# A change to a kernel

A Trainium2 kernel in raw Bass. Each change is traced through the code before it is run; then its result is given, and at the end why.

## The inputs

The reference program's inputs, by name, type and shape:

~~~text
x: float32 [64, 256, 256]
ctx_768: float32 [64, 120, 192]
L0_xattn_Wq: float32 [256, 256]
L0_xattn_Wk: float32 [192, 256]
L0_xattn_Wv: float32 [192, 256]
L0_xattn_Wo: float32 [256, 256]
L0_xattn_bo: float32 [256]
L0_ffn_ln1_g: float32 [256]
L0_ffn_ln1_b: float32 [256]
L0_ffn_w1: float32 [1024, 256]
L0_ffn_b1: float32 [1024]
L0_ffn_ln2_g: float32 [1024]
L0_ffn_ln2_b: float32 [1024]
L0_ffn_w2: float32 [256, 1024]
L0_ffn_b2: float32 [256]
~~~

## The kernel

This version passes the check below. Parts that the changes do not touch are left out, as marked.

~~~python
from contextlib import ExitStack
import numpy as np
import concourse.bass as bass
from concourse import mybir
P = 128
ALU = mybir.AluOpType
ACT = mybir.ActivationFunctionType
AX = mybir.AxisListType
F32 = mybir.dt.float32
F16 = mybir.dt.float16
BF16 = mybir.dt.bfloat16
HEADS = 8
LN_EPS = 1e-5
QMAX = 127.0
CLIP = 1e-5
MAGIC = 12582912.0
HALF_ONE = 1536.0
SUM_SCALE = 1.0 / 64.0
MAGIC_H = MAGIC + float(0x6600)
def live(b, n):
    return not isinstance(b, int) or 0 <= b < n
# ... lines 22 to 24 left out
def steps(eng, first, last, skew_first, skew_last, body, unroll=2, aside={}):
# ... lines 26 to 37 left out
def xattn_ffn(nc, KV, x, x_t, ctx_t_in, wq, wk, wv, wo, bo, ln1_g, ln1_b, w1, b1, ln2_g, ln2_b, w2, b2, out):
    NB, ROWS, D = x.shape
    KP = ctx_t_in.shape[3]
    F = w1.shape[2]
    T = ROWS // P
    C = D // P
    FC = F // P
# ... lines 45 to 52 left out
    with ExitStack() as ctx:
        def sb(name, shape, dt=F32, scope=ctx):
            return scope.enter_context(nc.sbuf_tensor(name, shape, dt))
        def sem(name):
            return ctx.enter_context(nc.semaphore(name))
        banks = ctx.enter_context(nc.psum_tensor("banks", [P, 8, 512], F32))
        bank = [banks[:, n, :] for n in range(4)]
# ... lines 60 to 80 left out
        w2_t = sb("w2_t", [P, FC, D], BF16)
# ... lines 82 to 91 left out
        h_dq = sb("h_dq", [P, NB, T])
# ... lines 93 to 210 left out
        w2_sum = sb("w2_sum", [P, D], BF16)
        neg_one = sb("neg_one", [P, P], F16)
        g_sum = sb("g_sum", [P, 2, T])
        g_nm = sb("g_nm", [P, 2, T])
# ... lines 215 to 218 left out
        g_inv = sb("g_inv", [P, 2, T])
        g_qs = sb("g_qs", [P, 2, T])
# ... lines 221 to 235 left out
        gelu_done = sem("gelu_done")
        gnm_done = sem("gnm_done")
        ssq_done = sem("ssq_done")
        gve_done = sem("gve_done")
        gr_done = sem("gr_done")
        g_centred = sem("g_centred")
        g_affine = sem("g_affine")
        g_maxed = sem("g_maxed")
        floor_set = sem("floor_set")
        g_inverted = sem("g_inverted")
        gqs_done = sem("gqs_done")
        gdq_done = sem("gdq_done")
        gq_done = sem("gq_done")
        gt_ps = sem("gt_ps")
        gt_done = sem("gt_done")
        y2_ps = sem("y2_ps")
        out_done = sem("out_done")
# ... lines 253 to 258 stand in the diff
        last_out = sem("last_out")
        last_stored = sem("last_stored")
        w_abs = sb("w_abs", [P, 2, 2])
        w_inv = sb("w_inv", [P, 2])
        early_mem = ExitStack()
        x_in = sb("x_in", [P, 2, T, D], scope=early_mem)
        xt = sb("xt", [P, 2, C, ROWS], scope=early_mem)
        x_sq = sb("x_sq", [P, 2, T, D], BF16, scope=early_mem)
        x1_sq = sb("x1_sq", [P, 2, T, D], BF16, scope=early_mem)
        r_bc = sb("r_bc", [P, 2, ROWS], scope=early_mem)
        ctx_t = sb("ctx_t", [P, 2, 2, KP], scope=early_mem)
        w1_raw = sb("w1_raw", [P, C, F], scope=early_mem)
        w2_raw = sb("w2_raw", [P, FC, D], scope=early_mem)
        b1_cols = sb("b1_cols", [P, F // P], scope=early_mem)
        b1_part = sb("b1_part", [P, 3, F // P], BF16, scope=early_mem)
        wq_sb = sb("wq_sb", [P, C, D], scope=early_mem)
# ... lines 275 to 277 left out
        g2_bc = sb("g2_bc", [P, F], scope=ffn_mem)
        b2n_bc = sb("b2n_bc", [P, F], scope=ffn_mem)
        bias_st = sb("bias_st", [P, 2, P], BF16, scope=ffn_mem)
        g = sb("g", [P, 2, T, F], scope=ffn_mem)
        gn_low = sb("gn_low", [P, 2, T, F + 4], scope=ffn_mem)
# ... lines 283 to 286 left out
        v_sb = sb("v_sb", [KV, 4, D], scope=late_mem)
        o_raw = sb("o_raw", [P, 2, C, ROWS], scope=late_mem)
        late_mem.close()
        res = sb("res", [P, 4, T, D], scope=ffn_mem)
        g_t = sb("g_t", [P, T, FC, P], F16, scope=ffn_mem)
        g_t_last = sb("g_t_last", [P, T, FC, P], F16, scope=ffn_mem)
        g_dev = sb("g_dev", [P, T, F], BF16, scope=ffn_mem)
        gn_high = sb("gn_high", [P, 2, T, F + 4], scope=ffn_mem)
        gn_rows = [gn_low[:, 0, :, :], gn_low[:, 1, :, :], gn_high[:, 0, :, :], gn_high[:, 1, :, :]]
        gn = [a[:, :, 0:F] for a in gn_rows]
        gn_floor = [a[:, :, F:F + 1] for a in gn_rows]
        gn_floored = [a[:, :, 0:F + 1] for a in gn_rows]
        gn_half = [a.bitcast(F16) for a in gn_rows]
        gt_p = banks[:, 0:T, :].bitcast(F16).rearrange("p t (f n) -> p t f n", n=P)
        gt_words = banks[:, 0:T, :]
        y2_last = [bank[3][:, 0:D], pair_a[:, 0, 0:D]]
        g_t_last_words = g_t_last[:, :, :, :].rearrange("p t f n -> p t (f n)").bitcast(F32)
        g_t_words = g_t[:, :, :, :].rearrange("p t f n -> p t (f n)").bitcast(F32)
        y2_p = bank[2].rearrange("p (t n) -> p t n", t=T)
        y2_tiles = [y2_p[:, t, :] for t in range(T)]
        biast_p = bank[3][:, 512 - P:512]
        u_p = [pair_a.rearrange("p a n -> p (a n)"), pair_b.rearrange("p a n -> p (a n)")]
# ... lines 309 to 315 left out
        with nc.Block() as block:
            @block.sync
            def _(sp):
                def load_rows():
                    for dst, src in ((g1_bc, ln1_g), (b1n_bc, ln1_b), (b2_bc, b2)):
                        sp.dma_start(dst[:, :], src.rearrange("(a n) -> a n", a=1).to_broadcast([P, D])).then_inc(rows_load, 16)
# ... lines 322 to 337 left out
                def load_last():
                    sp.dma_start(wo_sb[:, :, :], wo.rearrange("(c p) n -> p c n", p=P)).then_inc(s_load, 16)
                    sp.dma_start(bo_bc[:, :], bo.rearrange("(a n) -> a n", a=1).to_broadcast([P, D])).then_inc(s_load, 16)
                def load_gains():
                    sp.wait_ge(x_ssq, NB * T)
                    for dst, src in ((g2_bc, ln2_g), (b2n_bc, ln2_b)):
                        sp.wait_ge(kvq_ps, NB)
                        sp.dma_start(dst[:, :], src.rearrange("(a n) -> a n", a=1).to_broadcast([P, F])).then_inc(gains_loaded, 16)
# ... lines 346 to 358 left out
                def attn(i, n):
# ... lines 360 to 374 left out
                    if live(b, NB) and not (isinstance(b, int) and b == 0):
                        after(sp, q_done, b - 1)
                        sp.wait_ge(r_stored[p], i * 8 + 16 + 8 * p)
                        sp.dma_start(r_bc[:, p, :], r_rows[b].rearrange("(a n) -> a n", a=1).to_broadcast([P, ROWS])).then_inc(r_loaded[p], 16)
# ... lines 379 to 403 left out
            def _(pool):
# ... lines 405 to 432 left out
                def round_weight(n):
                    m, raw = weight_part(n)
                    pool.wait_ge(mean_done, 2)
                    pool.tensor_scalar(raw, raw, w_inv[:, m:m + 1], MAGIC, ALU.mult, ALU.add).then_inc(w_rounded, 1)
# ... lines 437 to 442 left out
                def split_scales(m):
# ... lines 444 to 448 left out
                    pool.tensor_copy(bias_row[:, v, :, 0:3], h_inv[:, v, :].unsqueeze(3).to_broadcast([P, n, T, 3])).then_inc(split_chain, 1)
# ... lines 450 to 452 left out
                    pool.tensor_copy(bias_row[:, v, :, 3:5], h_res[:, v, :].unsqueeze(3).to_broadcast([P, n, T, 2])).then_inc(split_chain, 1)
# ... lines 454 to 461 left out
                def add_bo(b, r):
                    pool.wait_ge(xr_loaded[r], (b - r) * 4 + 16)
                    pool.tensor_tensor(xr[:, r, :, :], xr[:, r, :, :], bo_bc[:, :].unsqueeze(1).to_broadcast([P, T, D]),
                                       ALU.add).then_inc(xr_done, 1)
                def add_b2(b, r):
                    pool.wait_ge(h_centred, b + 1)
                    pool.tensor_tensor(xr[:, r, :, :], xr[:, r, :, :], b2_bc[:, :].unsqueeze(1).to_broadcast([P, T, D]),
                                       ALU.add).then_inc(b2_done, 1)
# ... lines 470 to 477 left out
                def scale_rows(b, m):
                    after(pool, h_affine, b - 1)
                    pool.wait_ge(x1_ssq, b * T + T)
                    pool.tensor_tensor(f_ve[:, m, :], f_ssq[:, m, :], var_mul[:, :], ALU.mult).then_inc(f_ve_done, 1)
                    pool.wait_ge(f_ve_done, 2 * b + 1)
                    pool.tensor_tensor(f_ve[:, m, :], f_ve[:, m, :], var_add[:, :], ALU.add).then_inc(f_ve_done, 1)
                    pool.wait_ge(f_ve_done, 2 * b + 2)
                    pool.tensor_tensor(f_r[:, m, :], f_ve[:, m, :], neg_half[:, 0:T], ALU.pow).then_inc(f_r_done, 1)
                def attn(i, n):
# ... lines 487 to 491 left out
                    if live(b, NB):
                        pool.wait_ge(x_ssq, b * T + T)
                        pool.tensor_tensor(x_var[:, q, :], x_dev[:, q, :], inv_d3[:, :], ALU.mult).then_inc(r_chain, 1)
                        pool.wait_ge(r_chain, b * 2 + 1)
                        pool.tensor_tensor(x_ve[:, q, :], x_var[:, q, :], eps_t[:, :], ALU.add).then_inc(r_chain, 1)
# ... lines 497 to 514 left out
                def store(b, r):
                    pool.wait_ge(out_done, b * T + T)
                    pool.dma_start(out[b].rearrange("(t p) n -> p t n", p=P), res[:, r, :, :],
                                   accum_op=ALU.add).then_inc(stored[r], 16)
                def out_scale(b, r):
                    pool.tensor_tensor(g_dq[:, r, :], g_max[:, r, :], w_out[:, 0:1].to_broadcast([P, T]),
                                       ALU.mult).then_inc(gdq_done, 1)
                def quantise_rows(t, r):
                    p = r % 2
                    pool.tensor_scalar(gn[r][:, t, :], gn[r][:, t, :], g_qs[:, p, t:t + 1], MAGIC_H,
                                       ALU.mult, ALU.add).then_inc(gq_done, 1)
                def ffn(j, n):
# ... lines 527 to 529 left out
                    if live(b, NB):
                        if live(j, NB):
                            pool.wait_ge(g_affine, j * T + T)
                        pool.wait_ge(gqs_done, b + 1)
                        if isinstance(j, int) and j == 1:
                            pool.wait_ge(w_out_done, 1)
                        out_scale(b, r3)
# ... lines 537 to 539 left out
                    if live(b, NB):
                        after(pool, g_affine, j * T)
# ... lines 542 to 544 left out
                    if live(b, NB):
                        store(b, r)
# ... lines 547 to 562 left out
                quantise(NB - 2, 2)
                add_b2(NB - 1, 3)
                ffn(2, 2)
                quantise(NB - 1, 3)
                for r in range(4):
# ... lines 568 to 585 stand in the diff
            def _(dve):
                dve.memset(ones[:, :], 1.0).then_inc(s_const, 1)
                dve.memset(neg_one[:, :], -HALF_ONE).then_inc(s_const, 1)
                dve.memset(sum_sel[:, :, :], 0.0).then_inc(s_sel, 1)
                dve.memset(nm_part[:, :, :], 0.0).then_inc(s_sel, 1)
# ... lines 591 to 595 left out
                for c in range(C):
                    dve.scalar_tensor_tensor(out=wq_c[:, c, :], in0=bank[1][:, 0:D], scalar=-1.0 / D, in1=wq_sb[:, c, :],
                                             op0=ALU.mult, op1=ALU.add).then_inc(wq_centred, 1)
                dve.wait_ge(s_id, 2)
                dve.wait_ge(r_done, 1)
                dve.tensor_tensor(r_diag[:, :, :], ident_h[:, :].unsqueeze(2).to_broadcast([P, P, T]),
                                  x_r[:, 0, :].unsqueeze(1).to_broadcast([P, P, T]), ALU.mult).then_inc(r_spread, 1)
                dve.wait_ge(s_map, 5)
                dve.tensor_reduce(head_row[:, :], head_map[:, :, :, :], AX.XY, ALU.add).then_inc(s_head, 1)
                dve.tensor_reduce(part_sign[:, :], part_sel[:, :], AX.X, ALU.add).then_inc(s_head, 1)
                dve.tensor_reduce(block_row[:, :], head_map[:, :, :, :].rearrange("p c j b -> p b c j"), AX.XY, ALU.add).then_inc(s_head, 1)
                dve.wait_ge(s_head, 3)
                dve.tensor_copy(head_sel[:, :, :], head_row[:, :].unsqueeze(2).to_broadcast([P, C, KP])).then_inc(s_head, 1)
# ... lines 609 to 612 left out
                def mean_magnitude():
                    dve.wait_ge(mag_sum, 1)
                    dve.tensor_scalar(w_mean[:, :], bank[1][:, 0:2], 1.0 / (F * D), CLIP, ALU.mult, ALU.max).then_inc(mean_done, 1)
                    dve.wait_ge(mean_done, 1)
                    dve.reciprocal(w_inv[:, :], w_mean[:, :]).then_inc(mean_done, 1)
                    dve.tensor_scalar(w_out[:, :], w_mean[:, 1:2], 1.0 / QMAX, None, ALU.mult).then_inc(w_out_done, 1)
# ... lines 619 to 627 left out
                def invert_scales(n):
                    v = slice(SPLIT[n], SPLIT[n + 1])
                    if n == 2:
                        dve.wait_ge(hq_done, SPLIT[n + 1])
                        dve.tensor_scalar(h_dq[:, v, :], h_dq[:, v, :], w_mean[:, 0:1], None, ALU.mult).then_inc(scale_done, 1)
                    dve.wait_ge(scale_done, n + 1)
                    dve.reciprocal(h_inv[:, v, :], h_dq[:, v, :]).then_inc(scale_inv, 1)
                def split_last():
# ... lines 636 to 638 left out
                    dve.tensor_copy(bias_row[:, v, :, 0:3], h_inv[:, v, :].unsqueeze(3).to_broadcast([P, n, T, 3])).then_inc(last_split, 1)
# ... lines 640 to 642 left out
                    dve.tensor_copy(bias_row[:, v, :, 3:5], h_res[:, v, :].unsqueeze(3).to_broadcast([P, n, T, 2])).then_inc(last_split, 1)
# ... lines 644 to 655 left out
                def smallest(b, turned_maxima):
# ... lines 657 to 660 left out
                    dve.tensor_tensor(nm_t[:, :, :], nm_row[:, :].unsqueeze(1).to_broadcast([P, RB, 32]),
                                      block_sel[:, :].unsqueeze(2).to_broadcast([P, RB, 32]), ALU.mult).then_inc(nmt_done, 1)
                def attn(i, n):
# ... lines 664 to 678 left out
                    if live(b, NB):
                        dve.wait_ge(xr_done, b + 1)
                        dve.wait_ge(y_ps, b + 1)
                        dve.tensor_tensor(xr[:, r2, :, :], y_p, xr[:, r2, :, :], ALU.add).then_inc(x1_done, 1)
                    b = i - 1
                    if live(b, NB):
                        after(dve, spread_ps, b - 1)
                        dve.wait_ge(hi_done, b + 1)
                        dve.scalar_tensor_tensor(out=inv_part[:, q, :], in0=inv_hi[:, q, :], scalar=part_sign[:, 0:1],
                                                 in1=inv_sum[:, q, :], op0=ALU.mult, op1=ALU.add).then_inc(split_done, 1)
                    b = i - 3
                    if live(b, NB):
                        after(dve, hq_cast, b - 3)
                        dve.wait_ge(x1_ssq, b * T + T)
                        for t in range(T):
                            last = dve.scalar_tensor_tensor(out=h[:, r1, t, :], in0=xr[:, r1, t, :],
                                                            scalar=f_mean[:, q, t:t + 1], in1=g1_bc[:, :],
                                                            op0=ALU.subtract, op1=ALU.mult)
# ... lines 697 to 699 left out
                        for t in range(T):
                            last = dve.scalar_tensor_tensor(out=h[:, r1, t, :], in0=h[:, r1, t, :],
                                                            scalar=f_r[:, q, t:t + 1], in1=b1n_bc[:, :],
                                                            op0=ALU.mult, op1=ALU.add)
# ... lines 704 to 709 left out
                        dve.tensor_scalar(h_cl[:, q, :], h_max[:, q, :], CLIP, 1.0 / QMAX,
                                          ALU.max, ALU.mult).then_inc(h_clipped, 1)
# ... lines 712 to 714 left out
                    if live(b, NB):
                        after(dve, raw_ps, b - 1)
                        if isinstance(b, int) and b == 0:
# ... lines 718 to 721 left out
                        dve.tensor_tensor(q_t[:, p, :, :].rearrange("p m (t n) -> p m t n", t=T),
                                          q_p.rearrange("p m (t n) -> p m t n", t=T),
                                          r_bc[:, p, :].rearrange("p (n t) -> p t n", t=T).unsqueeze(1).to_broadcast([P, C, T, P]),
                                          ALU.mult).then_inc(q_done, 1)
                    b = i - 1
                    if live(b, NB):
# ... lines 728 to 730 left out
                        dve.tensor_tensor(o_t[:, q, :, :], spread_p, o_raw[:, q, :, :], ALU.mult).then_inc(on_done, 1)
                def invert_largest(j, n):
                    p = n % 2
                    after(dve, gqs_done, j - 1)
                    dve.wait_ge(g_maxed, j + 1)
                    dve.reciprocal(g_inv[:, p, :], g_max[:, n, :]).then_inc(g_inverted, 1)
                def centre(j, n):
# ... lines 738 to 747 stand in the diff
                def ffn(j, n, centred=False):
                    p = n % 2
                    if not centred:
                        centre(j, n)
                    dve.wait_ge(gr_done, j + 1)
                    for t in range(T):
                        dve.wait_ge(g_centred, j * T + t + 1)
                        dve.scalar_tensor_tensor(out=gn[n][:, t, :], in0=gn[n][:, t, :], scalar=g_r[:, p, t:t + 1],
                                                 in1=b2n_bc[:, :], op0=ALU.mult, op1=ALU.add).then_inc(g_affine, 1)
                    if isinstance(j, int) and j < 4:
                        dve.wait_ge(floor_set, j + 1)
                    after(dve, gdq_done, j - 3)
                    dve.wait_ge(g_affine, j * T + T)
                    dve.tensor_reduce(g_max[:, n, :], gn_floored[n], AX.X, ALU.max,
                                      apply_absolute_value=True).then_inc(g_maxed, 1)
                    if isinstance(j, int) and (j < 4 or j == NB - 1):
                        invert_largest(j, n)
                def add_y(b, r):
                    dve.wait_ge(xr_done, b + 1)
                    dve.wait_ge(y_ps, b + 1)
                    dve.tensor_tensor(xr[:, r, :, :], y_p, xr[:, r, :, :], ALU.add).then_inc(x1_done, 1)
# ... lines 769 to 773 left out
                def split(b, r):
# ... lines 775 to 777 left out
                    dve.scalar_tensor_tensor(out=inv_part[:, p, :], in0=inv_hi[:, p, :], scalar=part_sign[:, 0:1],
                                             in1=inv_sum[:, p, :], op0=ALU.mult, op1=ALU.add).then_inc(split_done, 1)
                def weigh(b, r):
# ... lines 781 to 784 left out
                    dve.tensor_tensor(o_t[:, p, :, :], spread_p, o_raw[:, p, :, :], ALU.mult).then_inc(on_done, 1)
                def statistics(b, r):
# ... lines 787 to 796 left out
                    dve.tensor_scalar(f_ve[:, p, :], f_mv[:, p, :, 1], 1.0 + LN_EPS, LN_EPS * LN_EPS,
                                      ALU.mult, ALU.add).then_inc(last_ve, 1)
                def centre_h(b, r, mean):
                    p = r % 2
                    dve.wait_ge(hq_cast, b - 3)
                    for t in range(T):
                        last = dve.scalar_tensor_tensor(out=h[:, r, t, :], in0=xr[:, r, t, :],
                                                        scalar=mean[t], in1=g1_bc[:, :],
                                                        op0=ALU.subtract, op1=ALU.mult)
                    last.then_inc(h_centred, 1)
                def affine_h(b, r):
# ... lines 808 to 810 left out
                    for t in range(T):
                        last = dve.scalar_tensor_tensor(out=h[:, r, t, :], in0=h[:, r, t, :],
                                                        scalar=f_r[:, p, t:t + 1], in1=b1n_bc[:, :],
                                                        op0=ALU.mult, op1=ALU.add)
# ... lines 815 to 820 left out
                    dve.tensor_scalar(h_cl[:, p, :], h_max[:, p, :], CLIP, 1.0 / QMAX,
                                      ALU.max, ALU.mult).then_inc(h_clipped, 1)
# ... lines 823 to 841 left out
                statistics(NB - 1, 3)
                centre_h(NB - 1, 3, [f_mv[:, 1, t, 0:1] for t in range(T)])
                ffn(2, 2)
                affine_h(NB - 1, 3)
                ffn(3, 3)
# ... lines 847 to 852 stand in the diff
                    dve.wait_ge(g_centred, (NB - 1) * T + t + 1)
                    dve.scalar_tensor_tensor(out=gn[3][:, t, :], in0=gn[3][:, t, :], scalar=g_r[:, 1, t:t + 1],
                                             in1=b2n_bc[:, :], op0=ALU.mult, op1=ALU.add).then_inc(g_affine, 1)
                dve.wait_ge(gdq_done, NB - 4)
                dve.wait_ge(gqs_done, NB - 2)
                dve.wait_ge(gq_done, (NB - 2) * T)
                for t in range(T):
                    dve.wait_ge(g_affine, (NB - 1) * T + t + 1)
                    dve.tensor_reduce(g_max[:, 3, t:t + 1], gn_floored[3][:, t, :], AX.X, ALU.max,
                                      apply_absolute_value=True).then_inc(last_max, 1)
                    dve.wait_ge(last_max, t + 1)
                    dve.reciprocal(g_inv[:, 1, t:t + 1], g_max[:, 3, t:t + 1]).then_inc(last_inv, 1)
# ... lines 865 to 871 stand in the diff
                dve.wait_ge(b2_done, NB)
                dve.wait_ge(stored[2], (NB - 4) * 4)
                dve.wait_ge(y2_ps, NB - 1)
                dve.wait_ge(gdq_done, NB)
                for t in range(T):
                    add_residual(NB - 2, t, 2, y2_tiles)
                dve.wait_ge(stored[3], (NB - 4) * 4)
                for t in range(T):
                    dve.wait_ge(last_y, t + 1)
                    add_residual(NB - 1, t, 3, y2_last)
            @block.scalar
            def _(act):
# ... lines 884 to 888 left out
                def place_weight(n):
                    m, part = n // 2, n % 2
                    raw, wt = ((w1_raw, w1_t), (w2_raw, w2_t))[m]
                    cols = slice(part * C * F // 2, (part + 1) * C * F // 2)
                    act.wait_ge(w_clamped, n + 1)
                    act.activation(wt[:, :, :].rearrange("p a n -> p (a n)")[:, cols],
                                   raw[:, :, :].rearrange("p a n -> p (a n)")[:, cols], ACT.Copy, bias=-MAGIC).then_inc(tern_done, 1)
                def magnitude(n):
                    m, part = n // 2, n % 2
                    raw, wt = ((w1_raw, w1_t), (w2_raw, w2_t))[m]
                    cols = slice(part * C * F // 2, (part + 1) * C * F // 2)
# ... lines 900 to 904 left out
                def scale_rows(n):
# ... lines 906 to 908 left out
                    act.activation(h_dq[:, v, :], h_dq[:, v, :], ACT.Copy, scale=w_mean[:, 0:1]).then_inc(scale_done, 1)
                aside[NB - 8] = lambda: scale_rows(0)
                aside[NB - 7] = lambda: scale_rows(1)
                def cast_rows(b, r):
                    act.wait_ge(hq_done, b + 1)
                    after(act, turned[r], (b - r) * 4)
                    act.activation(hq[:, r, :, :], h[:, r, :, :], ACT.Copy, bias=-MAGIC).then_inc(hq_cast, 1)
# ... lines 916 to 926 left out
                def copy_o(b, p):
                    after(act, on_done, b - 1)
                    act.wait_ge(o_ps, b + 1)
                    act.activation(o_raw[:, p, :, :], o_p, ACT.Copy).then_inc(o_done, 1)
                def high_half(b, p):
                    after(act, split_done, b - 1)
                    act.wait_ge(inv_done, b + 1)
                    act.activation(inv_hi[:, p, :], inv_sum[:, p, :], ACT.Copy).then_inc(hi_done, 1)
                def exponentials(b, p, banks_):
                    after(act, sum_ps, b - 1)
                    act.wait_ge(sc_ps, b + 1)
                    for j in banks_:
                        act.activation(probs[:, p, j, :, :], sc_p[0:KV, j, :, :], ACT.Exp, scale=SCALE).then_inc(probs_done, 1)
                def copy_keys_values(b, p, r):
# ... lines 941 to 943 left out
                    act.activation(k_t[:, p, :, :], k_p, ACT.Copy).then_inc(k_done, 1)
                    after(act, o_ps, b - 3)
                    act.activation(v_sb[:, r, :], v_p, ACT.Copy).then_inc(v_done, 1)
                def copy_first_scales():
                    act.wait_ge(r_spread_ps, 1)
                    act.activation(r_bc[:, 0, :], r_first_p, ACT.Copy).then_inc(r_first, 1)
                aside[-3] = copy_first_scales
                def attn(i, n):
# ... lines 952 to 954 left out
                    if isinstance(i, int) and i == 0:
# ... lines 956 to 961 left out
                    if live(b, NB):
                        after(act, r_chain, 2 * b - 3)
                        act.wait_ge(x_loaded[p], (b - p) * 8 + 16)
                        for t in range(T):
                            act.activation(x_sq[:, p, t, :], x_in[:, p, t, :], ACT.Copy,
                                           accum_out=x_sum[:, p, t:t + 1]).then_inc(x_summed, 1)
                        for t in range(T):
                            act.wait_ge(x_summed, b * T + t + 1)
                            act.activation(x_sq[:, p, t, :], x_in[:, p, t, :], ACT.Square, scale=-float(D),
                                           bias=x_sum[:, p, t:t + 1], accum_out=x_dev[:, p, t:t + 1]).then_inc(x_ssq, 1)
                    if isinstance(i, int) and i == NB - 1:
                        bias_turned(0, 0)
                    if live(i - 1, NB):
                        high_half(i - 1, q)
                    if live(i, NB) and not (isinstance(i, int) and i == 0):
# ... lines 977 to 989 stand in the diff
                    act.activation(g_nm[:, p, :], g_sum[:, p, :], ACT.Copy, scale=-1.0 / F).then_inc(gnm_done, 1)
                def deviations(b, p):
                    deviation(b, 0, p)
                    mean(b, p)
                    second_deviation(b, p)
                def second_deviation(b, p):
                    deviation(b, 1, p)
                    after(act, gr_done, b - 1)
                    act.wait_ge(ssq_done, b * T + T)
                    act.activation(g_ve[:, p, :], g_ssq[:, p, :], ACT.Copy, scale=1.0 / F ** 3, bias=LN_EPS).then_inc(gve_done, 1)
                def bias_turned(b, p):
                    act.wait_ge(bt_ps, b + 2)
                    after(act, u_ps, (b - 2) * T)
                    act.activation(bias_st[:, p, :], biast_p, ACT.Copy).then_inc(bt_done, 2)
                def quant_scale(b, r):
                    p = r % 2
                    after(act, gq_done, (b - 1) * T)
                    act.wait_ge(g_inverted, b + 1)
                    act.activation(g_qs[:, p, :], g_inv[:, p, :], ACT.Copy, scale=QMAX).then_inc(gqs_done, 1)
                def gelus_turned(b):
                    for t in range(T):
                        act.wait_ge(gt_ps, b * T + t + 1)
                        after(act, y2_ps, b)
                        act.activation(g_t_words[:, t, :], gt_words[:, t, :], ACT.Copy).then_inc(gt_done, 1)
                def residual(b, t, r):
                    act.wait_ge(y2_ps, b + 1)
                    act.wait_ge(gdq_done, b + 1)
                    if t == 0:
                        after(act, stored[r], (b - r) * 4)
                    act.activation(res[:, r, t, :], y2_p[:, t, :], ACT.Copy, scale=g_dq[:, r, t:t + 1]).then_inc(out_done, 1)
                def ffn(j, n):
                    q = 1 - n % 2
                    b = j + 1
                    if live(b, NB):
                        after(act, g_centred, j * T)
                        for t in range(T):
# ... lines 1026 to 1032 stand in the diff
                        for t in range(T):
                            residual(b, t, (n + 1) % 4)
                    b = j + 3
                    if n % 2 == 1 and live(b, NB):
                        bias_turned(b, n // 2)
                    b = j - 2
                    if live(b, NB):
                        gelus_turned(b)
                def copy_weight_sum():
                    act.wait_ge(w2s_ps, 1)
                    act.activation(w2_sum[:, :], w2s_p, ACT.Copy).then_inc(w2_summed, 1)
                aside[NB - 2] = copy_weight_sum
                steps(act, A0, NB, L0, L1, attn, 4, aside)
                act.activation(table[:, :], ones[:, 0:1], ACT.Gelu)
# ... lines 1047 to 1057 left out
                act.wait_ge(g_centred, T)
# ... lines 1059 to 1061 left out
                cast_rows(NB - 3, 1)
                quant_scale(0, 0)
                bias_turned(4, 0)
                ffn(2, 2)
                cast_rows(NB - 2, 2)
# ... lines 1067 to 1078 stand in the diff
                def strip(j):
                    return slice(32 * j, 32 * j + 32)
                pe.wait_ge(s_const, N_CONST)
                pe.wait_ge(wq_load, 16)
                for c in range(C):
                    last = pe.matmul(bank[1][:, 0:D], ones[:, :], wq_sb[:, c, :], start=(c == 0), stop=(c == C - 1))
# ... lines 1085 to 1099 left out
                def sum_weights():
# ... lines 1101 to 1104 left out
                    for f in range(FC):
                        last = pe.matmul(w2s_p, ident_b[:, :], w2_t[:, f, :], start=(f == 0), stop=(f == FC - 1))
                    last.then_inc(w2s_ps, 1)
                aside = {-2: row_maps, 0: last_loads, W_STEP + 12: sum_magnitudes}
                def rows_up(b, n):
                    pe.wait_ge(bt_done, b + 2 - n % 2)
                    if isinstance(b, int) and b < 6:
                        pe.wait_ge(turned[n], 16 * (b // 4) + 16)
                    for t in range(T):
                        after(pe, gelu_done, (b - 1) * T + t + 1)
                        for m in range(F // 512):
                            cols = slice(m * 512, (m + 1) * 512)
                            for c in range(C):
                                pe.matmul(u_p[t][:, cols], h_t[:, b, t * C + c, :], w1_t[:, c, cols],
                                          start=(c == 0), stop=False, skip_group_check=True)
                    for m in range(F // 512):
                        for t in range(T):
                            k = 32 * (T * (n % 2) + t)
                            cols = slice(m * 512, (m + 1) * 512)
                            last = pe.matmul(u_p[t][:, cols], bias_st[k:k + NBIAS, n // 2, :],
                                             bias_mov[k:k + NBIAS, cols], start=False, stop=True, skip_group_check=True)
                    last.then_inc(u_ps, T)
                def first_rows_up(t):
                    for m in range(F // 512):
                        cols = slice(m * 512, (m + 1) * 512)
                        for c in range(C):
                            pe.matmul(u_p[t][:, cols], h_t[:, 0, t * C + c, :], w1_t[:, c, cols],
                                      start=(c == 0), stop=False, skip_group_check=True)
                    for m in range(F // 512):
                        cols = slice(m * 512, (m + 1) * 512)
                        last = pe.matmul(u_p[t][:, cols], bias_st[32 * t:32 * t + NBIAS, 0, :],
                                         bias_mov[32 * t:32 * t + NBIAS, cols], start=False, stop=True, skip_group_check=True)
                    last.then_inc(u_ps, 1)
                def turn_bias(b):
                    after(pe, bt_done, b)
                    pe.matmul(biast_p, bias_row[:, bass.ds(b, 2), :, :].rearrange("p b t n -> p (b t n)"), ident_b[:, :],
                              start=True, stop=True).then_inc(bt_ps, 2)
                def turn_gelus(b, t, r):
                    after(pe, gt_done, (b - 1) * T + t + 1)
# ... lines 1144 to 1154 stand in the diff
                    if n % 2 == 1 and live(b, NB):
                        turn_bias(b)
                    b = j - 2
                    if live(b, NB):
                        if isinstance(b, int) and b == 0:
                            pe.wait_ge(on_done, NB)
                        for t in range(T):
                            pe.wait_ge(gq_done, b * T + t + 1)
                            if isinstance(b, int) and b == 0 and t == 1:
                                pe.wait_ge(x1_done, NB)
                            turn_gelus(b, t, r2)
# ... lines 1166 to 1169 left out
                    if live(b, NB):
                        after(pe, out_done, b * T)
                        if isinstance(b, int) and b == 0:
                            pe.wait_ge(x1_done, NB)
                            pe.wait_ge(w2_summed, 1)
                        for t in range(T):
                            rows_down(b, t, y2_tiles, g_t, t == 0)
                        pe.matmul(y2_p, neg_one[:, :], w2_sum[:, :].unsqueeze(1).to_broadcast([P, T, D]),
                                  start=False, stop=True, skip_group_check=True).then_inc(y2_ps, 1)
                def scores(b, p):
# ... lines 1180 to 1182 left out
                    for c in range(C):
                        for j in range(HC):
                            last = pe.matmul(sc_p[:, j, c, :], k_t[strip(j), p, c, :], q_t[strip(j), p, c, :],
                                             start=(c == 0), stop=False, skip_group_check=True)
# ... lines 1187 to 1221 left out
                def sums(b, p):
                    after(pe, on_done, b)
                    for c in range(C):
                        for t in range(T):
                            for j in range(HC):
                                last = pe.matmul(sum_p[strip(j), :], sum_sel[0:KV, c * T + t, :],
                                                 probs[:, p, j, c, t * P:(t + 1) * P],
                                                 start=(c == 0 and t == 0), stop=(c == C - 1 and t == T - 1),
                                                 skip_group_check=True)
# ... lines 1231 to 1274 left out
                def attn(i, n):
# ... lines 1276 to 1295 left out
                    if live(i, NB) and not (isinstance(i, int) and i == 0):
                        shift(i)
                    if live(i + 2, NB):
                        keys(i + 2, p)
                        if isinstance(i, int) and i == -2:
                            spread_first_scales()
                        if isinstance(i, int) and i == -1:
                            turn_first_minima()
                        queries(i + 2, p)
                    if isinstance(i, int) and i == -1:
                        shift(0)
                    if isinstance(i, int) and i == NB - 2:
                        sum_weights()
                    if isinstance(i, int) and i == NB - 1:
# ... lines 1310 to 1327 left out
                project(NB - 1, 1)
                ffn(1, 1)
                ffn(2, 2)
                ffn(3, 3)
                for r in range(4):
# ... lines 1333 to 1355 stand in the diff
def laid_out(inputs):
    a = {name: np.asarray(v) for name, v in inputs.items()}
    nb, rows, d = a["x"].shape
    a["x_t"] = a["x"].transpose(0, 2, 1).reshape(nb, d // P, P, rows).transpose(0, 2, 1, 3)
    turned = a["ctx_768"].transpose(0, 2, 1)
# ... lines 1361 to 1363 left out
    for name, w in (("w1_t", a["L0_ffn_w1"]), ("w2_t", a["L0_ffn_w2"])):
# ... lines 1365 to 1381 left out
~~~

## The check

Each version is built for the chip and then run in the instruction-level simulator with its race detector on. The run must end, and the outputs must be finite and agree with the reference within bounds. A version can fail by a data race, a semaphore race, a deadlock, NaN or inf, wrong values, a read of memory that it has not written, or a refusal by the build. The simulator fills memory that was never written with NaN and refuses most reads of bytes that still belong to an earlier tile.

## Change 1, to the kernel above

~~~diff
--- before.py
+++ after.py
@@ -253,6 +253,7 @@
         stored = [sem(f"stored{r}") for r in range(4)]
         last_max = sem("last_max")
         last_inv = sem("last_inv")
+        prev_qs = sem("prev_qs")
         last_qs = sem("last_qs")
         last_quant = sem("last_quant")
         last_y = sem("last_y")
@@ -568,18 +569,20 @@
                     pool.wait_ge(x1_stored[r], NB * 4)
                 ffn(3, 3)
                 steps(pool, 4, NB - 1, FFN_L0, FFN_L1, ffn, 4)
-                pool.wait_ge(g_affine, NB * T)
-                pool.wait_ge(gqs_done, NB - 1)
-                out_scale(NB - 2, 2)
+                pool.wait_ge(prev_qs, 1)
                 for t in range(T):
                     quantise_rows(t, 2)
+                out_scale(NB - 2, 2)
+                store(NB - 5, 3)
+                store(NB - 4, 0)
+                store(NB - 3, 1)
                 pool.wait_ge(last_qs, 1)
                 quantise_rows(0, 3)
-                store(NB - 5, 3)
+                pool.wait_ge(last_qs, 2)
+                pool.tensor_scalar(gn[3][:, 1, F // 2:F], gn[3][:, 1, F // 2:F], g_qs[:, 1, 1:2], MAGIC_H,
+                                   ALU.mult, ALU.add).then_inc(last_quant, 1)
                 pool.wait_ge(last_max, T)
                 out_scale(NB - 1, 3)
-                store(NB - 4, 0)
-                store(NB - 3, 1)
                 for r in range(4):
                     pool.wait_ge(stored[r], NB * 4 if r < 2 else NB * 4 - 16)
             @block.vector
@@ -738,10 +741,11 @@
                     p = n % 2
                     dve.wait_ge(gnm_done, j + 1)
                     after(dve, gt_ps, (j - 3) * T)
+                    last = isinstance(j, int) and j == NB - 1
                     for t in range(T):
-                        dve.scalar_tensor_tensor(out=gn[n][:, t, :], in0=g[:, p, t, :], scalar=g_nm[:, p, t:t + 1],
+                        dve.scalar_tensor_tensor(out=gn[n][:, t, :], in0=u_p[t] if last else g[:, p, t, :], scalar=g_nm[:, p, t:t + 1],
                                                  in1=g2_bc[:, :], op0=ALU.add, op1=ALU.mult).then_inc(g_centred, 1)
-                        if t == 0 and not (isinstance(j, int) and j < 5):
+                        if t == 0 and not last and not (isinstance(j, int) and j < 5):
                             invert_largest(j - 1, (n + 3) % 4)
                     if isinstance(j, int) and j < 4:
                         dve.memset(gn_floor[n], CLIP).then_inc(floor_set, 1)
@@ -847,6 +851,10 @@
                 invert_scales(2)
                 split_last()
                 steps(dve, 4, NB - 1, FFN_L0, FFN_L1, ffn, 4)
+                invert_largest(NB - 2, 2)
+                dve.wait_ge(g_inverted, NB - 1)
+                dve.wait_ge(gq_done, (NB - 3) * T)
+                dve.tensor_scalar(g_qs[:, 0, :], g_inv[:, 0, :], QMAX, None, ALU.mult).then_inc(prev_qs, 1)
                 centre(NB - 1, 3)
                 dve.wait_ge(gr_done, NB)
                 for t in range(T):
@@ -865,7 +873,7 @@
                     dve.wait_ge(last_inv, t + 1)
                     dve.tensor_scalar(g_qs[:, 1, t:t + 1], g_inv[:, 1, t:t + 1], QMAX, None, ALU.mult).then_inc(last_qs, 1)
                 dve.wait_ge(last_qs, T)
-                dve.tensor_scalar(gn[3][:, 1, :], gn[3][:, 1, :], g_qs[:, 1, 1:2], MAGIC_H, ALU.mult, ALU.add).then_inc(last_quant, 1)
+                dve.tensor_scalar(gn[3][:, 1, 0:F // 2], gn[3][:, 1, 0:F // 2], g_qs[:, 1, 1:2], MAGIC_H, ALU.mult, ALU.add).then_inc(last_quant, 1)
                 def add_residual(b, t, r, y):
                     dve.scalar_tensor_tensor(out=res[:, r, t, :], in0=y[t], scalar=g_dq[:, r, t:t + 1],
                                              in1=xr[:, r, t, :], op0=ALU.mult, op1=ALU.add).then_inc(last_out, 1)
@@ -977,13 +985,15 @@
                         exponentials(i, p, range(HC))
                     if live(i - 2, NB):
                         row_statistics(i - 2, p, (n + 2) % 4)
+                def gelus(b, t, p):
+                    return u_p[t] if isinstance(b, int) and b == NB - 1 else g[:, p, t, :]
                 def deviation(b, t, p):
                     act.wait_ge(gelu_done, b * T + t + 1)
-                    act.activation(g_dev[:, t, :], g[:, p, t, :], ACT.Square, scale=-float(F),
+                    act.activation(g_dev[:, t, :], gelus(b, t, p), ACT.Square, scale=-float(F),
                                    bias=g_sum[:, p, t:t + 1], accum_out=g_ssq[:, p, t:t + 1]).then_inc(ssq_done, 1)
                 def gelu(b, t, p):
                     act.wait_ge(u_ps, b * T + t + 1)
-                    act.activation(g[:, p, t, :], u_p[t], ACT.Gelu, scale=h_dq[:, b, t:t + 1],
+                    act.activation(gelus(b, t, p), u_p[t], ACT.Gelu, scale=h_dq[:, b, t:t + 1],
                                    accum_out=g_sum[:, p, t:t + 1]).then_inc(gelu_done, 1)
                 def mean(b, p):
                     act.wait_ge(gelu_done, b * T + T)
@@ -1026,7 +1036,7 @@
                             gelu(b, t, q)
                         deviations(b, q)
                     b = j - 1
-                    if live(b, NB):
+                    if live(b, NB - 2):
                         quant_scale(b, (n + 3) % 4)
                     b = j - 3
                     if live(b, NB):
@@ -1067,12 +1077,15 @@
                 ffn(3, 3)
                 cast_rows(NB - 1, 3)
                 steps(act, 4, NB, FFN_L0, FFN_L1, ffn, 4)
-                for t in range(T):
-                    residual(NB - 3, t, 1)
-                gelus_turned(NB - 2)
-                for t in range(T):
-                    act.wait_ge(gt_ps, (NB - 1) * T + t + 1)
-                    act.activation(g_t_last_words[:, t, :], gt_words[:, t, :], ACT.Copy).then_inc(gt_done, 1)
+                for b, words in ((NB - 2, g_t_last_words), (NB - 1, g_t_words)):
+                    for t in range(T):
+                        act.wait_ge(gt_ps, b * T + t + 1)
+                        if b == NB - 1 and t == 0:
+                            act.wait_ge(y2_ps, NB - 2)
+                        act.activation(words[:, t, :], gt_words[:, t, :], ACT.Copy).then_inc(gt_done, 1)
+                    if b == NB - 2:
+                        for t in range(T):
+                            residual(NB - 3, t, 1)
             @block.tensor
             def _(pe):
                 low, high = slice(0, HALF), slice(HALF, P)
@@ -1144,11 +1157,12 @@
                     for f in range(FC):
                         last = pe.transpose(gt_p[:, t, f, :], gn_half[r][:, t, 2 * f * P:2 * (f + 1) * P:2], ident_h[:, :])
                     last.then_inc(gt_ps, 1)
-                def rows_down(b, t, y, turned_rows, first):
+                def rows_down(b, t, y, turned_rows, first, final=False):
                     pe.wait_ge(gt_done, b * T + t + 1)
                     for f in range(FC):
-                        pe.matmul(y[t], turned_rows[:, t, f, :], w2_t[:, f, :],
-                                  start=(first and f == 0), stop=False, skip_group_check=True)
+                        last = pe.matmul(y[t], turned_rows[:, t, f, :], w2_t[:, f, :], start=(first and f == 0),
+                                         stop=(final and f == FC - 1), skip_group_check=True)
+                    return last
                 def ffn(j, n):
                     r2 = (n + 2) % 4
                     b = j + 3
@@ -1333,23 +1347,25 @@
                     pe.wait_ge(turned[r], NB * 4)
                 pe.wait_ge(last_split, 5)
                 steps(pe, 4, NB, FFN_L0, FFN_L1, ffn, 4)
-                pe.wait_ge(gq_done, (NB - 2) * T + 1)
-                turn_gelus(NB - 2, 0, 2)
+                for t in range(T):
+                    pe.wait_ge(gq_done, (NB - 2) * T + t + 1)
+                    turn_gelus(NB - 2, t, 2)
                 pe.wait_ge(out_done, (NB - 2) * T)
-                rows_down(NB - 2, 0, y2_tiles, g_t, True)
-                pe.wait_ge(gq_done, (NB - 2) * T + 2)
-                turn_gelus(NB - 2, 1, 2)
+                pe.matmul(y2_p, neg_one[:, :], w2_sum[:, :].unsqueeze(1).to_broadcast([P, T, D]),
+                          start=True, stop=False, skip_group_check=True)
+                for t in range(T):
+                    last = rows_down(NB - 2, t, y2_tiles, g_t_last, False, True)
+                last.then_inc(y2_ps, 1)
+                pe.wait_ge(g_centred, NB * T)
+                pe.wait_ge(ssq_done, NB * T)
+                for t in range(T):
+                    pe.matmul(y2_last[t], neg_one[:, :], w2_sum[:, :], start=True, stop=False, skip_group_check=True)
                 pe.wait_ge(gq_done, (NB - 1) * T + 1)
                 turn_gelus(NB - 1, 0, 3)
-                rows_down(NB - 2, 1, y2_tiles, g_t, False)
-                pe.matmul(y2_p, neg_one[:, :], w2_sum[:, :].unsqueeze(1).to_broadcast([P, T, D]),
-                          start=False, stop=True, skip_group_check=True).then_inc(y2_ps, 1)
-                rows_down(NB - 1, 0, y2_last, g_t_last, True)
-                pe.matmul(y2_last[0], neg_one[:, :], w2_sum[:, :], start=False, stop=True, skip_group_check=True).then_inc(last_y, 1)
-                pe.wait_ge(last_quant, 1)
+                pe.wait_ge(last_quant, 2)
                 turn_gelus(NB - 1, 1, 3)
-                rows_down(NB - 1, 1, y2_last, g_t_last, True)
-                pe.matmul(y2_last[1], neg_one[:, :], w2_sum[:, :], start=False, stop=True, skip_group_check=True).then_inc(last_y, 1)
+                for t in range(T):
+                    rows_down(NB - 1, t, y2_last, g_t, False, True).then_inc(last_y, 1)
 INS = ["x", "x_t", "ctx_t", "L0_xattn_Wq", "L0_xattn_Wk", "L0_xattn_Wv", "L0_xattn_Wo", "L0_xattn_bo",
        "L0_ffn_ln1_g", "L0_ffn_ln1_b", "w1_t", "L0_ffn_b1", "L0_ffn_ln2_g", "L0_ffn_ln2_b",
        "w2_t", "L0_ffn_b2"]
~~~

### Trace

1. Hunks in order:
 - New semaphore `prev_qs`.
 - Pool tail: the waits on `g_affine` and `gqs_done` become `prev_qs`. The three stores move up, and Pool quantises columns F/2:F of row 1 of `gn[3]`, incrementing `last_quant`.
 - DVE `centre`: for j = NB-1 it reads `u_p[t]` (PSUM), and the inner inversion is skipped.
 - DVE tail: inversion of NB-2 and its scale go into `g_qs[:, 0]`. The DVE quantisation of row 1 shrinks to half.
 - ACT: the last `gelu` writes `u_p[t]` in place and `deviation` reads it. `quant_scale` stops at NB-3. Tail copies go to `g_t_last` (NB-2) and `g_t` (NB-1), with `residual(NB-3)` between them.
 - PE: `rows_down` gains `final`. The tail is reordered, with the correction matmuls first.

2. Sizes. `u_p[t]` is a bank pair with two 512-column pieces, so F = 1024, T = 2, D = 256, FC = 8. `gt_p[t]` is bank t (1024 fp16 = 2 KiB). `y2_p` is bank 2, `y2_last[0]` is bank 3 columns 0:256, and `y2_last[1]` is the first bank of `pair_a`, inside `u_p[0]`.

3. Can the symbolic loop body miss `b == NB - 1`? The last gelu runs in ACT `ffn` at j = NB-2. The same function tests `live(j + 3, NB)`, which must turn false at j = NB-3 (n = 1, the residue implied by `ffn(2, 2)` and slot 3 for NB-1). A symbolic index would always be live and would ask for an extra `bt_ps`, so j from NB-3 on must be an integer. The values of FFN_L0/L1 are left out. The cut `live(b, NB - 2)` acts at j = NB-1 alone, so it also sees an integer.

4. In-place gelu: fp32 PSUM in and out on ACT is legal, since the Trainium skill's PSUM page allows ScalarE 4-byte writes. It waits `u_ps >= b*T+t+1`, and PE increments that by T after all of `rows_up`. PE does not write these banks again until `y2_last[1]`. DVE `centre` waits `gnm_done >= NB`, whose instruction follows `gelu_done >= NB*T`. Its operands are one PSUM tensor plus `g2_bc` in SBUF, so only one PSUM tensor input.

5. Overwrite of bank 4 by `y2_last[1]`: its readers are the squares and the centring. PE waits `g_centred >= NB*T` and `ssq_done >= NB*T`. Both reach exactly that count with the last increments, so every reader has finished.

6. Can ACT and DVE read one bank together? ACT runs deviation 0, the mean, then deviation 1 on `u_p[1]`. DVE after `gnm_done` reads `u_p[0]`, then `u_p[1]`. Nothing printed orders `deviation(NB-1, 1)` against the second centring read. The Trainium skill's PSUM page counts read against read on one bank and quadrant as a collision. In time, ACT may begin this block at `g_centred >= (NB-2)*T`, while DVE still has both centrings, both affine passes and the max of NB-2, then an inversion, a scale and one 1024-column centring of `u_p[0]`. ACT needs two gelus, two squares and a mean. Even if DVE were already waiting on the mean, its first pass is about (1024+151)/0.96 = 1224 ns, against about 280+853 = 1133 ns for deviation 1. The bytes are only read, so values hold. Overlap is possible in principle but unlikely in time, so this stays a risk.

7. `prev_qs` chain. DVE `ffn(NB-2)` brings `g_maxed` to NB-1. `invert_largest(NB-2, 2)` waits for that and for `gqs_done >= NB-3`, so `g_inv[:, 0]` is free from NB-4. `g_inverted` counts inversions 0 to NB-2, which is NB-1 and matches the wait. `gq_done >= (NB-3)*T` frees `g_qs[:, 0]` from the quantisation of NB-4. The later `gqs_done >= NB-2` is met by `quant_scale(NB-3)`, the last one left. No printed wait needs more.

8. Pool's removed waits. `g_affine >= NB*T` also kept `out_scale(NB-2, 2)` from overwriting `g_dq[:, 2]` before `residual(NB-6)` read it. Is that reader still ordered? The tail starts with `store(NB-5)`, so the loop's last store is NB-6, and it waits `out_done >= (NB-5)*T`, which is residual(NB-6) complete. This closes it. `g_max[:, 2]` and the affine values of `gn[2]` are complete by `prev_qs`. For `g_dq[:, 3]`, `store(NB-5)` precedes `out_scale(NB-1, 3)`.

9. Row 1 split. Pool waits `last_qs >= 2`, and DVE waits `last_qs >= T` before its half. Columns 0:512 and 512:1024 are disjoint, and the floor column is outside both. The max over row 1 finished at `last_max = 2`. `last_quant` gets exactly two increments and PE waits for 2, so neither can stand in for the other. `gq_done` reaches (NB-1)*T+1 from row 0 alone.

10. Deadlock walk. Pool quantises NB-2 after `prev_qs`. PE transposes both rows, needing `gt_done` up to (NB-2)*T, which ACT's last loop trip supplies. ACT copies them to `g_t_last`, then `residual(NB-3)` needs `y2_ps >= NB-2` and `gdq_done >= NB-2`, both from the loops. PE's `out_done >= (NB-2)*T` is then met. Pool's `store(NB-3)` needs the same residual and nothing from `last_qs`. DVE `centre(NB-1)` waits on no PE tail work. ACT's wait `y2_ps >= NB-2` before `g_t` is already met. No cycle.

11. Buffers `g_t_last` and `g_t`. The first is used once, for NB-2. The second is overwritten at NB-1 only after `y2_ps >= NB-2`, when rows_down(NB-3) has finished. PE names `g_t_last` for NB-2 and `g_t` for NB-1, matching ACT.

12. Accumulation. `y2_p` opens with one start matmul over all 512 columns, and both halves then add with start false. No second start strikes bank 2. Each `y2_last[t]` opens in its own bank, and only banks 0 and 1 receive transposes in between. Bank 3's transposed bias was read before `rows_up(NB-1)` by `bt_done`. The values are integers far below 2^24, so moving the -1536 correction first leaves the sum exact. `last_y` rises once per row, and `last` is the final matmul of each row.

13. DVE's final residual waits `y2_ps >= NB-1` and `gdq_done >= NB`, then `stored[3] >= (NB-4)*4`, which `store(NB-5, 3)` completes. The res slots are free in time.

14. Weighing: no certain fault was found. The riskiest access is the PSUM-resident last gelu. Its overwrite is closed by `pe.wait_ge(ssq_done, NB * T)` beside the `g_centred` wait, and the unordered pair of bank reads in step 6 remains the main doubt. The forecast is a pass, with a data race as the alternative.

Verdict before the run: it passes the check (chance of passing: 77 in 100).

### Result

The version failed with a data race.

~~~text
PsumBankConflict: PSUM bank conflict (core 0): DVE READ(banks) and the earlier Activation READ(banks) both use PSUM bank 6, partitions 0-31, and nothing orders them: the earlier instruction is Activation instruction #1812 and engine DVE is only synchronized with Activation instructions through #1811.
Prior Instruction I-6381 : ACT Activation wait:S[gelu_done]>=128 out=[dt.bfloat16@g_dev_set+1024:[[2048, 128], [1, 1024]], dt.float32@g_ssq_set+3:[[4, 128], [1, 1]]] in=[dt.float32@banks_set+3072:[[4096, 128], [1, 1024]], dt.float32@g_sum_set+3:[[4, 128], [1, 1]], -1024, 0] func=ActivationFunctionType.Square  update:S[ssq_done]++1
Current Instruction I-4208 : DVE TensorScalarPtr out=[dt.float32@gn_high_set+3084:[[4112, 128], [1, 1024]]] in=[dt.float32@banks_set+3072:[[4096, 128], [1, 1024]], dt.float32@g_nm_set+3:[[4, 128], [1, 1]], dt.float32@g2_bc_set:[[1024, 128], [1, 1024]]] op0=AluOpType.add reverse0=False op1=AluOpType.mult reverse1=False apply_transpose=False is_tensor_scalar_addr=False is_scalar_tensor_tensor=True is_tensor_tensor_scan=False negate_second_output=False  update:S[g_centred]++1
~~~

## Trying a fix

Step 6 found this pair. Activation #1812 is `deviation(NB-1, 1)`; I-4208 is the `t = 1` pass of `centre`. Both read bank 6, the start of `u_p[1]`, and `gnm_done` covers ACT only through #1811. That pass must wait for `ssq_done`.

~~~diff
--- before.py
+++ after.py
@@ -744,4 +744,6 @@
                     last = isinstance(j, int) and j == NB - 1
                     for t in range(T):
+                        if last:
+                            dve.wait_ge(ssq_done, j * T + t + 1)
                         dve.scalar_tensor_tensor(out=gn[n][:, t, :], in0=u_p[t] if last else g[:, p, t, :], scalar=g_nm[:, p, t:t + 1],
                                                  in1=g2_bc[:, :], op0=ALU.add, op1=ALU.mult).then_inc(g_centred, 1)
~~~

With `NB = 64` and `T = 2` the waits ask for 127 and 128, one per square, so each centring follows the square on its bank pair. ACT's second square needs only `gelu_done`, not this centring, so no cycle arises. ACT alone increments `ssq_done`, in order, so the first wait is not raced by the next increment. The main risk is a second fault in the rearranged tail that the first one hid. Chance of passing: 85 in 100.

The patched version passed the check.

The run confirms that the missing order was the fault and shows no second one under this check; a chip was not tried. The patch cures it. In the printed lines ACT alone raises `ssq_done`; for the left-out lines this was assumed. The wait for 127 adds no order, since `gnm_done` already follows the first square; the wait for 128 gives up the overlap of the second square with the second centring. Calling `mean` after `deviation(b, 1, p)` for NB-1 would be another place, untested.

## Why change 1 failed

The Trainium skill's PSUM page decides: two different engines may not use one bank and quadrant at once, read against read included. Before the change both reads were of `g` in SBUF, where no bank rule applies. On a chip, overlapping reads raise the collision error and mostly return wrong data; whether these two overlap in time was not run, and nothing in the failing version prevents it.

The trace in hindsight. Step 6 found the exact pair, then kept it only as a risk, "unlikely in time". The check fails a version for a data race, and an unordered pair of two engines on one PSUM bank and quadrant is reported as one, so a duration estimate cannot close it. The estimate was thin too: 1224 ns against 1133 ns leaves 91 ns, uses a `tensor_tensor` add formula for another instruction that reads PSUM, and counts no cost for `accum_out`. "The bytes are only read, so values hold" contradicts the PSUM page, which reports wrong data for colliding readers.

Step 14 repeated the error with "no certain fault". The missing order followed from the printed `gnm_done` wait and the order in `deviations`, whatever the timing.

Step 5 holds, but its waits protect the later overwrite by PE, which is another pair.

To carry over. When a change moves a buffer from SBUF to PSUM, list every pair of accesses by two engines to one bank and 32-partition quadrant, readers against readers too, and demand an order for each, given by semaphores directly or through other instructions. An estimate of durations does not replace that order.
